# A change to a kernel

A Trainium2 kernel in Tile for eight cores. Each change is traced through the code before it is run; then its result is given, and at the end why.

## The reference

~~~python
import numpy as np
import jax
import jax.numpy as jnp
def _softmax(x, axis=-1):
    return jax.nn.softmax(x, axis=axis)
def _gelu(x):
    return jax.nn.gelu(x, approximate=True)
def _silu(x):
    return jax.nn.silu(x)
def _sigmoid(x):
    return jax.nn.sigmoid(x)
def _layernorm(x, axis=-1, eps=1e-05):
    m = jnp.mean(x, axis=axis, keepdims=True)
    v = jnp.var(x, axis=axis, keepdims=True)
    return (x - m) / jnp.sqrt(v + eps)
def _scatter_add(tgt, idx, src, axis=0):
    return tgt.at[idx].add(src)
def _segment_sum(src, seg, n):
    return jax.ops.segment_sum(src, seg, n)
kernel_name = 'mk_cond_resid_d1_seqx_r2_45fdf4'
def setup_float32(seed: int=0):
    np.random.seed(seed)
    _w = jnp.asarray
    def _rec_inputs():
        import jax
        import jax.numpy as jnp
        _rk = jax.random.key(0)
        x = -0.000125 + 0.9999 * jax.random.normal(jax.random.fold_in(_rk, 1), (32, 512, 512), jnp.float32)
        _lenS = 512 - jax.random.randint(jax.random.fold_in(_rk, 7), (32,), 0, max(1, 512 // 4) + 1, jnp.int32)
        _lenS2 = 512 - jax.random.randint(jax.random.fold_in(_rk, 8), (32,), 0, max(1, 512 // 4) + 1, jnp.int32)
        cond_1024 = -0.00493535 + 1.00056 * jax.random.normal(jax.random.fold_in(_rk, 11), (32, 512), jnp.float32)
        return (x, cond_1024)
    x, cond_1024 = _rec_inputs()
    def _L0_cond_setup():
        import jax, jax.numpy as jnp
        import numpy as np
        import math
        N, T, D, H = (64, 256, 512, 512)
        key = jax.random.key(0)
        k1, k2, k3, k4 = jax.random.split(key, 4)
        x = jax.random.normal(k1, (N, T, D), dtype=jnp.float32)
        h0 = jax.random.normal(k2, (N, H), dtype=jnp.float32)
        Wx = jax.random.normal(k3, (D, 4 * H), dtype=jnp.float32) / math.sqrt(D)
        Wh = jax.random.normal(k4, (H, 4 * H), dtype=jnp.float32) / math.sqrt(H)
        b = jnp.zeros((4 * H,), dtype=jnp.float32)
        return {'x': x, 'h0': h0, 'Wx': Wx, 'Wh': Wh, 'b': b}
    _L0_cond_all = _L0_cond_setup()
    _L0_cond_in = {k: v for k, v in _L0_cond_all.items() if k in ('Wx', 'Wh', 'b')}
    del _L0_cond_all
    return {'x': x, 'cond_1024': cond_1024, 'L0_cond_Wx': _L0_cond_in['Wx'], 'L0_cond_Wh': _L0_cond_in['Wh'], 'L0_cond_b': _L0_cond_in['b']}
def reference_float32(x, cond_1024, L0_cond_Wx, L0_cond_Wh, L0_cond_b):
    import jax
    import jax.numpy as jnp
    def _L0_cond_ref(x, h0, Wx, Wh, b):
        import jax, jax.numpy as jnp
        import numpy as np
        import math
        N, T, D, H = (64, 256, 512, 512)
        Hdim = h0.shape[1]
        c0 = jnp.zeros_like(h0)
        xW = jnp.einsum('ntd,dk->tnk', x, Wx) + b
        def step(carry, xw_t):
            prev_h, prev_c = carry
            a = xw_t + prev_h @ Wh
            i = jax.nn.sigmoid(a[:, :Hdim])
            f = jax.nn.sigmoid(a[:, Hdim:2 * Hdim])
            o = jax.nn.sigmoid(a[:, 2 * Hdim:3 * Hdim])
            g = jnp.tanh(a[:, 3 * Hdim:])
            next_c = f * prev_c + i * g
            next_h = o * jnp.tanh(next_c)
            return ((next_h, next_c), next_h)
        _, hs = jax.lax.scan(step, (h0, c0), xW)
        return jnp.transpose(hs, (1, 0, 2))
    x = x + _L0_cond_ref(x, cond_1024, L0_cond_Wx, L0_cond_Wh, L0_cond_b)
    return x
_drawn_inputs = setup_float32
def setup_float32(seed=0):
    import zlib
    import numpy as np
    out = dict(_drawn_inputs(seed))
    spreads = {'L0_cond_b': (0.0, 0.1)}
    factors = {}
    for name, (base, spread) in spreads.items():
        noise = np.random.default_rng([zlib.crc32(name.encode()), seed]).standard_normal(out[name].shape)
        drawn = base * np.exp(spread * noise) if base else spread * noise
        out[name] = jnp.asarray(drawn.astype(out[name].dtype))
    for name, factor in factors.items():
        out[name] = (out[name] * factor).astype(out[name].dtype)
    return out
def setup_inputs():
    return {k: jnp.asarray(v).astype(jnp.bfloat16) for k, v in setup_float32(0).items()}
def reference(**inputs):
    out = reference_float32(**{k: v.astype(jnp.float32) for k, v in inputs.items()})
    return jax.tree.map(lambda v: v.astype(jnp.bfloat16), out)
~~~

## The kernel

This version passes the check below.

~~~python
from contextlib import ExitStack
import concourse.bass as bass
from concourse import mybir
from concourse.masks import make_identity
BF = mybir.dt.bfloat16
F32 = mybir.dt.float32
AF = mybir.ActivationFunctionType
OP = mybir.AluOpType
ET = mybir.EngineType
GROUPS = [[0], [1, 2], [3]]
CHUNK_GROUP = {j: g for g, js in enumerate(GROUPS) for j in js}
GATE = [2, 0, 1, 3]
SB = 16
XB = 32
def input_shard_spec():
    b = ("core_a", "core_b", "hbm")
    return {"x": (b, None, None), "cond_1024": (b, None)}
def plan(T, queues):
    P, ODUE, GAP = 26.7, 400, 200
    arrive = {(0, k): 0.0 for k in range(4)}
    free = {"PE": 0.0, "ACT": 0.0, "DVE": 0.0}
    left, pend, wait, done, log = {}, [], [], {}, []
    hold_bank, reads = {}, {}
    low = {"ACT": [], "DVE": []}
    queues = [list(q) for q in queues]
    def add(t):
        for j in range(4):
            g = CHUNK_GROUP[j]
            for k in range(4):
                for s in range(4):
                    key = ("o" if s == 0 else "a", t, g)
                    left[key] = left.get(key, 0) + 1
                    pend.append((t * 1e5 + g * GAP + (ODUE if s == 0 else 0), k, t, j, s, key))
        pend.sort()
    add(0)
    steps = 1
    def put(q):
        _, _, dur, task = q.pop(0)
        log.append((free["PE"], ("fill", task)))
        if task[0] == "tr":
            e, h = ("ACT", 158) if task[1] == "x" else ("DVE", 203)
            low[e].append((free["PE"] + dur + 205, h, ("low",) + task[1:]))
        free["PE"] += dur
    def room(q):
        return q and q[0][0] < steps and (q[0][3][0] != "tr" or len(low["ACT"]) + len(low["DVE"]) < 2)
    while True:
        best = None
        for x in pend:
            a = arrive.get((x[2], x[1]))
            if a is None or reads.get(x[5][2], 0):
                continue
            m = max(free["PE"], a, hold_bank.get(x[5][2], 0))
            if best is None or m < best[1] - 1e-9:
                best = ("PE", m, x)
        cand = [best] if best else []
        for e in ("ACT", "DVE"):
            ws = [w for w in wait if w[0] == e]
            m = 1e30
            if ws:
                m = min(max(free[e], w[1]) for w in ws)
                cand.append((e, m, min((w for w in ws if max(free[e], w[1]) <= m + 1e-9), key=lambda w: w[2])))
            if low[e]:
                r, h, task = low[e][0]
                if max(free[e], r) + h <= m:
                    cand.append((e, max(free[e], r), (e, r, h, task)))
        if not cand:
            break
        e, m, x = min(cand, key=lambda c: c[1])
        if e == "PE":
            for q in queues:
                while room(q) and m - free["PE"] >= 0.6 * q[0][2]:
                    put(q)
            m = max(m, free["PE"])
            pend.remove(x)
            free["PE"] = m + P
            _, k, t, j, s, key = x
            log.append((m, ("mm", t, j, s, k)))
            left[key] -= 1
            if left[key] == 0:
                reads[key[2]] = reads.get(key[2], 0) + 1
                wait.append(("ACT", m + 200, t * 1e5 + (0 if key[0] == "a" else 300), ("sig",) + key))
            if steps < T and t == steps - 1 and k == 3:
                add(steps)
                steps += 1
                for q in queues:
                    while room(q) and q[0][1] < steps:
                        put(q)
        elif x[3][0] == "low":
            low[e].pop(0)
            log.append((m, x[3]))
            free[e] = m + x[2]
        else:
            wait.remove(x)
            kind, z, t, g = x[3]
            js = GROUPS[g]
            n = 4 * len(js)
            log.append((m, x[3]))
            if kind == "sig":
                reads[g] -= 1
                h = 51 + (3 * n if z == "a" else n) / 1.2
                hold_bank[g] = m + h + 174
                if z == "a":
                    wait.append(("DVE", m + h + 152, t * 1e5 + 1, ("op1", z, t, g)))
                else:
                    done["o", t, g] = m + h + 152
            elif kind == "op1":
                h = 69 + 2 * n / 0.96
                wait.append(("DVE", m + h + 127, t * 1e5 + 0.5, ("op2", z, t, g)))
            elif kind == "op2":
                h = 69 + n / 0.96
                wait.append(("ACT", m + h + 128, t * 1e5, ("tanh", z, t, g)))
            elif kind == "tanh":
                h = 93 + n / 1.2
                done["t", t, g] = m + h + 142
            else:
                h = 69 + n / 0.96
                for j in js:
                    arrive[t + 1, j] = m + h + 149
            free[e] = m + h
            if kind in ("sig", "tanh") and ("o", t, g) in done and ("t", t, g) in done:
                wait.append(("DVE", max(done.pop(("o", t, g)), done.pop(("t", t, g))), t * 1e5, ("h", z, t, g)))
    rest = [("fill", f[3]) for q in queues for f in q]
    return [y for _, _, y in sorted((a, i, y) for i, (a, y) in enumerate(log))], rest
def kernel(tc, ins, outs):
    nc = tc.nc
    x, cond, Wx, Wh, bvec = (ins[k] for k in ("x", "cond_1024", "L0_cond_Wx", "L0_cond_Wh", "L0_cond_b"))
    out = outs[0]
    B, T, D = x.shape
    NX = T // XB
    with ExitStack() as es:
        cp = es.enter_context(tc.tile_pool(name="const", bufs=1))
        wp = es.enter_context(tc.tile_pool(name="work", bufs=3))
        op = es.enter_context(tc.tile_pool(name="outp", bufs=3))
        gp = es.enter_context(tc.tile_pool(name="gates", bufs=2, space=bass.MemoryType.PSUM))
        tp = es.enter_context(tc.tile_pool(name="tps", bufs=2, space=bass.MemoryType.PSUM))
        wx = cp.tile([128, 4, 2048], BF, name="wx")
        wh = cp.tile([128, 4, 2048], BF, name="wh")
        xn = cp.tile([128, NX, 512], BF, name="xn")
        xT = [cp.tile([128, 4, XB, 4], BF, name=f"xT{i}") for i in range(NX)]
        h0 = cp.tile([128, 4, 4], BF, name="h0")
        hist = [cp.tile([128, 4, XB, 4], BF, name=f"hist{i}") for i in range(NX)]
        ident = cp.tile([128, 128], BF, name="ident")
        biasT = cp.tile([128, 128], BF, name="biasT")
        c0 = cp.tile([4, 512], BF, name="c0")
        def load_x(i):
            nc.sync.dma_start(out=xn[:, i], in_=x[:, i * XB:(i + 1) * XB, :].rearrange("b t d -> t b d"))
        load_x(0)
        for k in range(4):
            nc.sync.dma_start(out=wx[:, k], in_=Wx[k * 128:(k + 1) * 128, :])
        nc.scalar.dma_start(out=c0[:], in_=cond[:, :])
        nc.gpsimd.memset(biasT[:], 0.0)
        for s in range(4):
            nc.scalar.dma_start(out=biasT[s * 4:(s + 1) * 4, :], in_=bvec[GATE[s] * 512:(GATE[s] + 1) * 512].rearrange("(j m) -> j m", m=128))
        for k in range(4):
            nc.scalar.dma_start(out=wh[:, k], in_=Wh[k * 128:(k + 1) * 128, :])
        for i in range(1, NX):
            load_x(i)
        make_identity(nc, ident[:])
        inds = []
        for gi, js in enumerate(GROUPS):
            nj = len(js)
            ind = cp.tile([128, SB, 4, nj, 4], BF, name=f"ind{gi}")
            for a, j in enumerate(js):
                src = ident[:, j:j + 13:4].unsqueeze(1).unsqueeze(3).to_broadcast([128, SB, 4, 4])
                nc.vector.tensor_copy(out=ind[:, :, :, a, :], in_=src)
            nc.vector.tensor_scalar_mul(ind[:, :, 3], ind[:, :, 3], 2.0)
            inds.append(ind)
        for k in range(4):
            nc.vector.tensor_scalar_mul(wx[:, k, 1536:2048], wx[:, k, 1536:2048], 2.0)
        for k in range(4):
            nc.vector.tensor_scalar_mul(wh[:, k, 1536:2048], wh[:, k, 1536:2048], 2.0)
        for k in range(4):
            pt = tp.tile([128, 128], BF, name="pt")
            nc.tensor.transpose(pt[:, 0:4], c0[:, k * 128:(k + 1) * 128], ident[:4, :4])
            nc.vector.tensor_copy(out=h0[:, k, :], in_=pt[:, 0:4])
        pts = {}
        def transpose(z, i, k):
            pts[z, i, k] = tp.tile([128, 128], BF, name="pt")
            src = xn[:, i, k * 128:(k + 1) * 128] if z == "x" else hist[i][:, k].rearrange("p t b -> p (t b)")
            nc.tensor.transpose(pts[z, i, k][:], src, ident[:])
        ys = {}
        def finish(z, i, k):
            pt = pts.pop((z, i, k))
            if z == "x":
                nc.scalar.copy(xT[i][:, k], pt[:].rearrange("p (t b) -> p t b", b=4))
                return
            if k == 0:
                ys[i] = op.tile([128, 512], BF, name="y")
            y = ys[i]
            nc.vector.tensor_tensor(out=y[:, k * 128:(k + 1) * 128], in0=pt[:], in1=xn[:, i, k * 128:(k + 1) * 128], op=OP.add)
            if k == 3:
                every = op.tile([128, 8, 512], BF, name="every")
                with tc.collective(replica_groups=[list(range(8))], shared_outs=[every[:]], sems=1) as cc:
                    (recv,) = cc.sems
                    cc.remote_dma_broadcast_einops(every[:], y[:], remote_sem=recv, repeat="R p f -> S p R f")
                    cc.wait_inc(recv, 16, acquire=[every[:]])
                for r in range(8):
                    q = nc.scalar if i == NX - 1 and r % 2 else nc.sync
                    q.dma_start(out=out[r * B:(r + 1) * B, i * XB:(i + 1) * XB, :].rearrange("b t d -> t b d"), in_=every[:, r])
        for k in range(4):
            transpose("x", 0, k)
            finish("x", 0, k)
        S, TH, UV = {}, {}, {}
        for gi, js in enumerate(GROUPS):
            n = 4 * len(js)
            s = wp.tile([128, 5 * n], F32, name=f"S{gi}")
            nc.vector.memset(s[:, 4 * n:5 * n], 0.5)
            S[0, gi] = s
        blocks = {}
        def psum(bk, gi):
            if (bk, gi) not in blocks:
                blocks[bk, gi] = gp.tile([128, SB, 4, len(GROUPS[gi]), 4], F32, name=f"ps{gi}")
            return blocks[bk, gi]
        def fill_list(bk):
            r = []
            for gi, js in enumerate(GROUPS):
                w = 4 // len(js)
                r += [("bias", bk, gi, t) for t in range(0, SB, w)]
                r += [("x", bk, gi, s, a, k) for s in range(4) for a in range(len(js)) for k in range(4)]
            return r
        def fill(f):
            bk, gi = f[1], f[2]
            ps = psum(bk, gi)
            js = GROUPS[gi]
            if f[0] == "bias":
                t, w = f[3], 4 // len(js)
                nc.tensor.matmul(ps[:, t:t + w], biasT[:], inds[gi][:, t:t + w], start=(t == 0), stop=False, skip_group_check=True)
            else:
                s, a, k = f[3:]
                col = GATE[s] * 512 + js[a] * 128
                nc.tensor.matmul(ps[:, :, s, a, :], wx[:, k, col:col + 128], xT[bk * SB // XB][:, k, bk * SB % XB:bk * SB % XB + SB, :],
                                 start=False, stop=False, skip_group_check=True)
        def mm(t, j, s, k):
            gi = CHUNK_GROUP[j]
            a = GROUPS[gi].index(j)
            col = GATE[s] * 512 + j * 128
            nc.tensor.matmul(psum(t // SB, gi)[:, t % SB, s, a, :], wh[:, k, col:col + 128], hist[(t - 1) // XB][:, k, (t - 1) % XB] if t else h0[:, k],
                             start=False, stop=(k == 3), skip_group_check=True)
        def step(kind, z, t, gi):
            js = GROUPS[gi]
            nj = len(js)
            n = 4 * nj
            s = S[t, gi]
            if kind == "sig":
                ps = psum(t // SB, gi)
                if z == "a":
                    nc.scalar.activation(s[:, n:4 * n], ps[:, t % SB, 1:4], AF.Sigmoid)
                else:
                    nc.scalar.activation(s[:, 0:n], ps[:, t % SB, 0], AF.Sigmoid)
            elif kind == "op1":
                UV[gi] = wp.tile([128, 2 * n], F32, name=f"uv{gi}")
                nc.vector.scalar_tensor_tensor(UV[gi][:], s[:, 3 * n:5 * n], 0.5, s[:, n:3 * n], OP.subtract, OP.mult)
            elif kind == "op2":
                S[t + 1, gi] = wp.tile([128, 5 * n], F32, name=f"S{gi}")
                nc.vector.scalar_tensor_tensor(S[t + 1, gi][:, 4 * n:5 * n], UV[gi][:, 0:n], 0.5, UV[gi][:, n:2 * n], OP.add, OP.add)
            elif kind == "tanh":
                TH[gi] = wp.tile([128, n], F32, name=f"th{gi}")
                nc.scalar.activation(TH[gi][:], S[t + 1, gi][:, 4 * n:5 * n], AF.Tanh, bias=-1.0, scale=2.0)
            else:
                nc.vector.tensor_tensor(out=hist[t // XB][:, js[0]:js[0] + nj, t % XB], in0=s[:, 0:n], in1=TH[gi][:], op=OP.mult)
        NB = T // SB
        fills = []
        for bk in range(1, NB):
            fl = fill_list(bk)
            for i, f in enumerate(fl):
                fills.append(((bk - 1) * SB + 1, (bk - 1) * SB + 2 + (i * (SB - 3)) // len(fl), 53.4, f))
        trs = [((i - 2) * XB + 6 * k, (i - 2) * XB + 6 * k + 6, 107, ("tr", "x", i, k)) for i in range(1, NX) for k in range(4)]
        trs += [((i + 1) * XB + 3 + 6 * k, (i + 1) * XB + 9 + 6 * k, 107, ("tr", "y", i, k)) for i in range(NX) for k in range(4)]
        trs.sort()
        with tc.manual_schedule(engines={ET.PE, ET.Activation, ET.DVE}):
            for f in fill_list(0):
                fill(f)
            order, rest = plan(T, [fills, trs])
            for task in order:
                if task[0] == "fill":
                    (transpose if task[1][0] == "tr" else fill)(*(task[1][1:] if task[1][0] == "tr" else task[1:]))
                elif task[0] == "mm":
                    mm(*task[1:])
                elif task[0] == "low":
                    finish(*task[1:])
                else:
                    step(*task)
            for _, f in rest:
                transpose(*f[1:])
                finish(*f[1:])
~~~

## The check

Each version is built for the chip and then run in the instruction-level simulator with its race detector on. The run must end, and the outputs must be finite and agree with the reference within bounds. A version can fail by a data race, a semaphore race, a deadlock, NaN or inf, wrong values, a read of memory that it has not written, or a refusal by the build. The simulator fills memory that was never written with NaN and refuses most reads of bytes that still belong to an earlier tile. Tile gives a tile its slot at its first write; tiles of one tag take their slots in the order in which the code first writes them, while other ready work may be reordered; a deadlock over slots is found when the kernel is built.

## Change 1, to the kernel above

~~~diff
--- before.py
+++ after.py
@@ -7,119 +7,161 @@
 AF = mybir.ActivationFunctionType
 OP = mybir.AluOpType
 ET = mybir.EngineType
-GROUPS = [[0], [1, 2], [3]]
-CHUNK_GROUP = {j: g for g, js in enumerate(GROUPS) for j in js}
 GATE = [2, 0, 1, 3]
-SB = 16
+CB = 32
+WIN = CB // 4
 XB = 32
+ORDER = [
+    (0.5140, -1), (0.6030, 10), (0.6038, 6), (0.6847, 26), (0.6915, 14), (0.7910, 9), (0.8450, 15), (0.9115, 5),
+    (0.9322, 11), (0.9747, 7), (0.9749, 8), (0.9758, 4), (0.9773, 13), (0.9891, 16), (0.9915, 12), (1.0018, 3),
+    (1.0366, 0), (1.1933, 25), (1.1956, 27), (1.2505, 24), (1.2992, 1), (1.3007, 2), (1.3008, 22), (1.3010, 21),
+    (1.3091, 23), (1.3173, 20), (1.4497, 30), (1.4587, 28), (1.4597, 29), (1.4604, -1), (1.4711, 31), (1.5068, -1),
+    (1.5703, -1), (1.5712, 19), (1.5934, 17), (1.6000, 18), (1.6000, -1),
+]
 def input_shard_spec():
     b = ("core_a", "core_b", "hbm")
     return {"x": (b, None, None), "cond_1024": (b, None)}
-def plan(T, queues):
-    P, ODUE, GAP = 26.7, 400, 200
+def block_of(t, j):
+    e = WIN * (j + 1)
+    return (0, 0) if t < e else (1 + (t - e) // CB, e + (t - e) // CB * CB)
+def plan(T, fills, trs):
+    P, N, L = 26.7, 4, 1e30
+    seq = []
+    for t in range(T):
+        for pos, e in ORDER:
+            if t == 0 and e >= 0 and e % 4 < 3:
+                pos = -1 + 0.1 * (e % 4) + 0.01 * (e // 16) + 0.001 * (e // 4 % 4)
+            seq.append((t + pos, t, e))
+    seq.sort()
     arrive = {(0, k): 0.0 for k in range(4)}
-    free = {"PE": 0.0, "ACT": 0.0, "DVE": 0.0}
-    left, pend, wait, done, log = {}, [], [], {}, []
-    hold_bank, reads = {}, {}
+    c_at = {(0, g): 0.0 for g in range(4)}
+    left, sig_end, o_at, th_at, a_at = {}, {}, {}, {}, {}
+    pe = act = dve = 0.0
+    wait = {"ACT": [], "DVE": []}
     low = {"ACT": [], "DVE": []}
-    queues = [list(q) for q in queues]
-    def add(t):
-        for j in range(4):
-            g = CHUNK_GROUP[j]
-            for k in range(4):
-                for s in range(4):
-                    key = ("o" if s == 0 else "a", t, g)
-                    left[key] = left.get(key, 0) + 1
-                    pend.append((t * 1e5 + g * GAP + (ODUE if s == 0 else 0), k, t, j, s, key))
-        pend.sort()
-    add(0)
-    steps = 1
-    def put(q):
-        _, _, dur, task = q.pop(0)
-        log.append((free["PE"], ("fill", task)))
+    log = []
+    fills, trs = list(fills), list(trs)
+    ip = 0
+    def bank_ready(t, o, g):
+        m = 0.0
+        for tt, oo in ((t, 1 - o), (t - 1, 0), (t - 1, 1)):
+            if tt >= 0 and left.get((tt, oo, g), 1) == 0:
+                e = sig_end.get((tt, oo, g))
+                if e is None:
+                    return None
+                m = max(m, e)
+        return m
+    def put(task):
+        nonlocal pe
+        log.append((pe, ("fill", task)))
+        d = 53.4
         if task[0] == "tr":
-            e, h = ("ACT", 158) if task[1] == "x" else ("DVE", 203)
-            low[e].append((free["PE"] + dur + 205, h, ("low",) + task[1:]))
-        free["PE"] += dur
-    def room(q):
-        return q and q[0][0] < steps and (q[0][3][0] != "tr" or len(low["ACT"]) + len(low["DVE"]) < 2)
+            d = 107
+            q, h = ("ACT", 158) if task[1] == "x" else ("DVE", 203)
+            low[q].append((pe + d + 205, h, ("low",) + task[1:]))
+        pe += d
+    def fill_ok(f, now):
+        if f[0] > tcur:
+            return False
+        e = f[0] - 1
+        return e < 0 or all(sig_end.get((e, o, (f[2][2] - 1) % 4), L) <= now + 30 for o in (0, 1))
+    tcur = 0
     while True:
-        best = None
-        for x in pend:
-            a = arrive.get((x[2], x[1]))
-            if a is None or reads.get(x[5][2], 0):
-                continue
-            m = max(free["PE"], a, hold_bank.get(x[5][2], 0))
-            if best is None or m < best[1] - 1e-9:
-                best = ("PE", m, x)
-        cand = [best] if best else []
-        for e in ("ACT", "DVE"):
-            ws = [w for w in wait if w[0] == e]
-            m = 1e30
-            if ws:
-                m = min(max(free[e], w[1]) for w in ws)
-                cand.append((e, m, min((w for w in ws if max(free[e], w[1]) <= m + 1e-9), key=lambda w: w[2])))
-            if low[e]:
-                r, h, task = low[e][0]
-                if max(free[e], r) + h <= m:
-                    cand.append((e, max(free[e], r), (e, r, h, task)))
+        cand = []
+        if ip < len(seq):
+            _, t, e = seq[ip]
+            if e < 0:
+                cand.append((pe, 0, "PE", None))
+            else:
+                a = arrive.get((t, e % 4))
+                if a is not None:
+                    r = bank_ready(t, e // 16, e // 4 % 4)
+                    if r is not None:
+                        cand.append((max(pe, a, r), 0, "PE", None))
+        for q, free in (("ACT", act), ("DVE", dve)):
+            m = L
+            if wait[q]:
+                w = min(wait[q], key=lambda w: (max(free, w[0]), w[0]))
+                m = max(free, w[0])
+                cand.append((m, 1, q, w))
+            if low[q]:
+                r, h, task = low[q][0]
+                if max(free, r) + h <= m:
+                    cand.append((max(free, r), 2, q, low[q][0]))
         if not cand:
             break
-        e, m, x = min(cand, key=lambda c: c[1])
-        if e == "PE":
-            for q in queues:
-                while room(q) and m - free["PE"] >= 0.6 * q[0][2]:
-                    put(q)
-            m = max(m, free["PE"])
-            pend.remove(x)
-            free["PE"] = m + P
-            _, k, t, j, s, key = x
-            log.append((m, ("mm", t, j, s, k)))
-            left[key] -= 1
-            if left[key] == 0:
-                reads[key[2]] = reads.get(key[2], 0) + 1
-                wait.append(("ACT", m + 200, t * 1e5 + (0 if key[0] == "a" else 300), ("sig",) + key))
-            if steps < T and t == steps - 1 and k == 3:
-                add(steps)
-                steps += 1
-                for q in queues:
-                    while room(q) and q[0][1] < steps:
-                        put(q)
-        elif x[3][0] == "low":
-            low[e].pop(0)
-            log.append((m, x[3]))
-            free[e] = m + x[2]
+        m, cls, q, x = min(cand, key=lambda c: c[:2])
+        if q == "PE":
+            _, t, e = seq[ip]
+            ip += 1
+            tcur = max(tcur, t)
+            if e < 0:
+                pe = m
+                npend = len(low["ACT"]) + len(low["DVE"])
+                if trs and trs[0][0] <= t and npend == 0:
+                    put(trs.pop(0)[2])
+                elif fills and fill_ok(fills[0], m):
+                    put(fills.pop(0)[2])
+                last = ip >= len(seq) or all(y[2] >= 0 or y[1] > t for y in seq[ip:ip + 40])
+                while last and fills and fills[0][1] <= t and fill_ok(fills[0], 1e29):
+                    put(fills.pop(0)[2])
+                continue
+            o, g = e // 16, e // 4 % 4
+            n = 1 if o else 3
+            for s in ((0,) if o else (1, 2, 3)):
+                log.append((m, ("mm", t, g, s, e % 4)))
+            pe = m + n * P
+            left[t, o, g] = left.get((t, o, g), 4) - 1
+            if left[t, o, g] == 0:
+                wait["ACT"].append((m + (n - 1) * P + 200, ("sig", o, t, g)))
+            continue
+        if cls == 2:
+            low[q].pop(0)
+            log.append((m, x[2]))
+            if q == "ACT":
+                act = m + x[1]
+            else:
+                dve = m + x[1]
+            continue
+        wait[q].remove(x)
+        log.append((m, x[1]))
+        kind, o, t, g = x[1]
+        if kind == "sig":
+            h = 51 + (1 if o else 3) * N / 1.2
+            sig_end[t, o, g] = m + h + 174
+            if o:
+                o_at[t, g] = m + h + 152
+            else:
+                a_at[t, g] = m + h + 152
+                if (t, g) in c_at:
+                    wait["DVE"].append((max(a_at[t, g], c_at[t, g]), ("op1", 0, t, g)))
+        elif kind == "op1":
+            h = 69 + 2 * N / 0.96
+            wait["DVE"].append((m + h + 127, ("op2", 0, t, g)))
+        elif kind == "op2":
+            h = 69 + N / 0.96
+            wait["ACT"].append((m + h + 135, ("tanh", 0, t, g)))
+        elif kind == "tanh":
+            h = 51 + N / 1.2
+            th_at[t, g] = m + h + 137
+        elif kind == "dup":
+            h = 51 + N / 1.2
+            c_at[t + 1, g] = m + h + 152
+            if (t + 1, g) in a_at:
+                wait["DVE"].append((max(a_at[t + 1, g], c_at[t + 1, g]), ("op1", 0, t + 1, g)))
         else:
-            wait.remove(x)
-            kind, z, t, g = x[3]
-            js = GROUPS[g]
-            n = 4 * len(js)
-            log.append((m, x[3]))
-            if kind == "sig":
-                reads[g] -= 1
-                h = 51 + (3 * n if z == "a" else n) / 1.2
-                hold_bank[g] = m + h + 174
-                if z == "a":
-                    wait.append(("DVE", m + h + 152, t * 1e5 + 1, ("op1", z, t, g)))
-                else:
-                    done["o", t, g] = m + h + 152
-            elif kind == "op1":
-                h = 69 + 2 * n / 0.96
-                wait.append(("DVE", m + h + 127, t * 1e5 + 0.5, ("op2", z, t, g)))
-            elif kind == "op2":
-                h = 69 + n / 0.96
-                wait.append(("ACT", m + h + 128, t * 1e5, ("tanh", z, t, g)))
-            elif kind == "tanh":
-                h = 93 + n / 1.2
-                done["t", t, g] = m + h + 142
-            else:
-                h = 69 + n / 0.96
-                for j in js:
-                    arrive[t + 1, j] = m + h + 149
-            free[e] = m + h
-            if kind in ("sig", "tanh") and ("o", t, g) in done and ("t", t, g) in done:
-                wait.append(("DVE", max(done.pop(("o", t, g)), done.pop(("t", t, g))), t * 1e5, ("h", z, t, g)))
-    rest = [("fill", f[3]) for q in queues for f in q]
+            h = 69 + N / 0.96
+            arrive[t + 1, g] = m + h + 149
+            if t + 1 < T:
+                wait["ACT"].append((m + h + 129, ("dup", 0, t, g)))
+        if q == "ACT":
+            act = m + h
+        else:
+            dve = m + h
+        if kind in ("sig", "tanh") and (t, g) in o_at and (t, g) in th_at:
+            wait["DVE"].append((max(o_at.pop((t, g)), th_at.pop((t, g))), ("h", 0, t, g)))
+    assert ip == len(seq) and not fills
+    rest = [y[2] for y in trs]
     return [y for _, _, y in sorted((a, i, y) for i, (a, y) in enumerate(log))], rest
 def kernel(tc, ins, outs):
     nc = tc.nc
@@ -127,150 +169,163 @@
     out = outs[0]
     B, T, D = x.shape
     NX = T // XB
+    oblocks = [(i * XB, XB) for i in range(NX - 1)]
+    for n in (16, 8, 4, 4):
+        oblocks.append((oblocks[-1][0] + oblocks[-1][1], n) if oblocks else (0, n))
     with ExitStack() as es:
         cp = es.enter_context(tc.tile_pool(name="const", bufs=1))
         wp = es.enter_context(tc.tile_pool(name="work", bufs=3))
         op = es.enter_context(tc.tile_pool(name="outp", bufs=3))
-        gp = es.enter_context(tc.tile_pool(name="gates", bufs=2, space=bass.MemoryType.PSUM))
-        tp = es.enter_context(tc.tile_pool(name="tps", bufs=2, space=bass.MemoryType.PSUM))
+        gp = es.enter_context(tc.tile_pool(name="gates", bufs=5, space=bass.MemoryType.PSUM))
+        qp = es.enter_context(tc.tile_pool(name="cells", bufs=1, space=bass.MemoryType.PSUM))
+        tp = es.enter_context(tc.tile_pool(name="tps", bufs=1, space=bass.MemoryType.PSUM))
         wx = cp.tile([128, 4, 2048], BF, name="wx")
         wh = cp.tile([128, 4, 2048], BF, name="wh")
         xn = cp.tile([128, NX, 512], BF, name="xn")
-        xT = [cp.tile([128, 4, XB, 4], BF, name=f"xT{i}") for i in range(NX)]
+        xo = cp.tile([64, 4, 512], BF, name="xo")
+        xT = cp.tile([128, 4, T * 4], BF, name="xT")
         h0 = cp.tile([128, 4, 4], BF, name="h0")
         hist = [cp.tile([128, 4, XB, 4], BF, name=f"hist{i}") for i in range(NX)]
         ident = cp.tile([128, 128], BF, name="ident")
         biasT = cp.tile([128, 128], BF, name="biasT")
         c0 = cp.tile([4, 512], BF, name="c0")
+        cells = [qp.tile([128, 2, 2, 4], F32, name=f"cells{i}") for i in range(2)]
         def load_x(i):
             nc.sync.dma_start(out=xn[:, i], in_=x[:, i * XB:(i + 1) * XB, :].rearrange("b t d -> t b d"))
         load_x(0)
-        for k in range(4):
-            nc.sync.dma_start(out=wx[:, k], in_=Wx[k * 128:(k + 1) * 128, :])
+        nc.gpsimd.memset(biasT[:], 0.0)
         nc.scalar.dma_start(out=c0[:], in_=cond[:, :])
-        nc.gpsimd.memset(biasT[:], 0.0)
         for s in range(4):
             nc.scalar.dma_start(out=biasT[s * 4:(s + 1) * 4, :], in_=bvec[GATE[s] * 512:(GATE[s] + 1) * 512].rearrange("(j m) -> j m", m=128))
         for k in range(4):
-            nc.scalar.dma_start(out=wh[:, k], in_=Wh[k * 128:(k + 1) * 128, :])
+            nc.sync.dma_start(out=wx[:, k], in_=Wx[k * 128:(k + 1) * 128, :])
+        for k in range(4):
+            nc.sync.dma_start(out=wh[:, k], in_=Wh[k * 128:(k + 1) * 128, :])
         for i in range(1, NX):
             load_x(i)
+        for i, (t0, n) in enumerate(oblocks[NX - 1:]):
+            nc.sync.dma_start(out=xo[:4 * n, i], in_=x[:, t0:t0 + n, :].rearrange("b t d -> t b d"))
         make_identity(nc, ident[:])
-        inds = []
-        for gi, js in enumerate(GROUPS):
-            nj = len(js)
-            ind = cp.tile([128, SB, 4, nj, 4], BF, name=f"ind{gi}")
-            for a, j in enumerate(js):
-                src = ident[:, j:j + 13:4].unsqueeze(1).unsqueeze(3).to_broadcast([128, SB, 4, 4])
-                nc.vector.tensor_copy(out=ind[:, :, :, a, :], in_=src)
-            nc.vector.tensor_scalar_mul(ind[:, :, 3], ind[:, :, 3], 2.0)
-            inds.append(ind)
-        for k in range(4):
-            nc.vector.tensor_scalar_mul(wx[:, k, 1536:2048], wx[:, k, 1536:2048], 2.0)
-        for k in range(4):
-            nc.vector.tensor_scalar_mul(wh[:, k, 1536:2048], wh[:, k, 1536:2048], 2.0)
-        for k in range(4):
-            pt = tp.tile([128, 128], BF, name="pt")
-            nc.tensor.transpose(pt[:, 0:4], c0[:, k * 128:(k + 1) * 128], ident[:4, :4])
-            nc.vector.tensor_copy(out=h0[:, k, :], in_=pt[:, 0:4])
+        ind = cp.tile([128, 4, 4, 4, 4], BF, name="ind")
+        for j in range(4):
+            nc.vector.tensor_copy(out=ind[:, j], in_=ident[:, j:j + 13:4].unsqueeze(1).unsqueeze(3).to_broadcast([128, 4, 4, 4]))
+        for j in range(4):
+            nc.vector.tensor_scalar_mul(ind[:, j, :, 3], ind[:, j, :, 3], 2.0)
         pts = {}
         def transpose(z, i, k):
-            pts[z, i, k] = tp.tile([128, 128], BF, name="pt")
-            src = xn[:, i, k * 128:(k + 1) * 128] if z == "x" else hist[i][:, k].rearrange("p t b -> p (t b)")
-            nc.tensor.transpose(pts[z, i, k][:], src, ident[:])
+            pt = pts[z, i, k] = tp.tile([128, 128], BF, name="pt")
+            if z == "x":
+                nc.tensor.transpose(pt[:], xn[:, i, k * 128:(k + 1) * 128], ident[:])
+            else:
+                t0, n = oblocks[i]
+                nc.tensor.transpose(pt[:4 * n], hist[t0 // XB][:, k, t0 % XB:t0 % XB + n].rearrange("p t b -> p (t b)"), ident[:])
         ys = {}
         def finish(z, i, k):
             pt = pts.pop((z, i, k))
             if z == "x":
-                nc.scalar.copy(xT[i][:, k], pt[:].rearrange("p (t b) -> p t b", b=4))
+                nc.scalar.copy(xT[:, k, i * XB * 4:(i + 1) * XB * 4], pt[:])
                 return
+            t0, n = oblocks[i]
             if k == 0:
-                ys[i] = op.tile([128, 512], BF, name="y")
+                ys[i] = op.tile([4 * n, 512], BF, name=f"y{n}")
             y = ys[i]
-            nc.vector.tensor_tensor(out=y[:, k * 128:(k + 1) * 128], in0=pt[:], in1=xn[:, i, k * 128:(k + 1) * 128], op=OP.add)
-            if k == 3:
-                every = op.tile([128, 8, 512], BF, name="every")
-                with tc.collective(replica_groups=[list(range(8))], shared_outs=[every[:]], sems=1) as cc:
-                    (recv,) = cc.sems
-                    cc.remote_dma_broadcast_einops(every[:], y[:], remote_sem=recv, repeat="R p f -> S p R f")
-                    cc.wait_inc(recv, 16, acquire=[every[:]])
+            xs = xn[:, i] if n == XB else xo[:4 * n, i - NX + 1]
+            nc.vector.tensor_tensor(out=y[:, k * 128:(k + 1) * 128], in0=pt[:4 * n], in1=xs[:, k * 128:(k + 1) * 128], op=OP.add)
+            if k < 3:
+                return
+            every = op.tile([4 * n, 8, 512], BF, name=f"every{n}")
+            with tc.collective(replica_groups=[list(range(8))], shared_outs=[every[:]], sems=1) as cc:
+                (recv,) = cc.sems
+                cc.remote_dma_broadcast_einops(every[:], y[:], remote_sem=recv, repeat="R p f -> S p R f")
+                cc.wait_inc(recv, 16, acquire=[every[:]])
+            late = t0 + n == T
+            if n < 8:
+                for t in range(n):
+                    q = nc.scalar if late and t % 2 else nc.sync
+                    q.dma_start(out=out[:, t0 + t, :].rearrange("(r b) d -> b r d", b=B), in_=every[t * B:(t + 1) * B])
+            else:
                 for r in range(8):
-                    q = nc.scalar if i == NX - 1 and r % 2 else nc.sync
-                    q.dma_start(out=out[r * B:(r + 1) * B, i * XB:(i + 1) * XB, :].rearrange("b t d -> t b d"), in_=every[:, r])
+                    q = nc.sync
+                    q.dma_start(out=out[r * B:(r + 1) * B, t0:t0 + n, :].rearrange("b t d -> t b d"), in_=every[:, r])
+        for k in range(4):
+            pt = tp.tile([128, 128], BF, name="pt")
+            nc.tensor.transpose(pt[:, 0:4], c0[:, k * 128:(k + 1) * 128], ident[:4, :4])
+            nc.vector.tensor_copy(out=h0[:, k, :], in_=pt[:, 0:4])
         for k in range(4):
             transpose("x", 0, k)
             finish("x", 0, k)
-        S, TH, UV = {}, {}, {}
-        for gi, js in enumerate(GROUPS):
-            n = 4 * len(js)
-            s = wp.tile([128, 5 * n], F32, name=f"S{gi}")
-            nc.vector.memset(s[:, 4 * n:5 * n], 0.5)
-            S[0, gi] = s
+        S, UV = {}, {}
+        for g in range(4):
+            S[0, g] = wp.tile([128, 20], F32, name=f"S{g}")
+            nc.vector.memset(S[0, g][:, 16:20], 0.5)
+        for k in range(4):
+            nc.vector.tensor_scalar_mul(wx[:, k, 1536:2048], wx[:, k, 1536:2048], 2.0)
+        for k in range(4):
+            nc.vector.tensor_scalar_mul(wh[:, k, 1536:2048], wh[:, k, 1536:2048], 2.0)
         blocks = {}
-        def psum(bk, gi):
-            if (bk, gi) not in blocks:
-                blocks[bk, gi] = gp.tile([128, SB, 4, len(GROUPS[gi]), 4], F32, name=f"ps{gi}")
-            return blocks[bk, gi]
-        def fill_list(bk):
-            r = []
-            for gi, js in enumerate(GROUPS):
-                w = 4 // len(js)
-                r += [("bias", bk, gi, t) for t in range(0, SB, w)]
-                r += [("x", bk, gi, s, a, k) for s in range(4) for a in range(len(js)) for k in range(4)]
+        def psum(b, j):
+            if (b, j) not in blocks:
+                blocks[b, j] = gp.tile([128, CB, 4, 4], F32, name="ps")
+            return blocks[b, j]
+        def span(b, j):
+            t0 = 0 if b == 0 else WIN * (j + 1) + CB * (b - 1)
+            return t0, min(T, WIN * (j + 1) + CB * b)
+        def pieces(b, j):
+            t0, t1 = span(b, j)
+            r = [("bias", b, j, t, min(t + 4, t1)) for t in range(t0, t1, 4)]
+            r += [("x", b, j, t, min(t + 16, t1), k, s) for t in range(t0, t1, 16) for k in range(4) for s in range(4)]
             return r
         def fill(f):
-            bk, gi = f[1], f[2]
-            ps = psum(bk, gi)
-            js = GROUPS[gi]
-            if f[0] == "bias":
-                t, w = f[3], 4 // len(js)
-                nc.tensor.matmul(ps[:, t:t + w], biasT[:], inds[gi][:, t:t + w], start=(t == 0), stop=False, skip_group_check=True)
-            else:
-                s, a, k = f[3:]
-                col = GATE[s] * 512 + js[a] * 128
-                nc.tensor.matmul(ps[:, :, s, a, :], wx[:, k, col:col + 128], xT[bk * SB // XB][:, k, bk * SB % XB:bk * SB % XB + SB, :],
+            kind, b, j, t, t1 = f[:5]
+            t0 = span(b, j)[0]
+            ps = psum(b, j)[:, t - t0:t1 - t0]
+            if kind == "bias":
+                nc.tensor.matmul(ps, biasT[:], ind[:, j, :t1 - t], start=(t == t0), stop=False, skip_group_check=True)
+            else:
+                k, s = f[5:]
+                col = GATE[s] * 512 + j * 128
+                nc.tensor.matmul(ps[:, :, s], wx[:, k, col:col + 128], xT[:, k, t * 4:t1 * 4].rearrange("p (t b) -> p t b", b=4),
                                  start=False, stop=False, skip_group_check=True)
         def mm(t, j, s, k):
-            gi = CHUNK_GROUP[j]
-            a = GROUPS[gi].index(j)
+            b, t0 = block_of(t, j)
             col = GATE[s] * 512 + j * 128
-            nc.tensor.matmul(psum(t // SB, gi)[:, t % SB, s, a, :], wh[:, k, col:col + 128], hist[(t - 1) // XB][:, k, (t - 1) % XB] if t else h0[:, k],
+            nc.tensor.matmul(psum(b, j)[:, t - t0, s, :], wh[:, k, col:col + 128], hist[(t - 1) // XB][:, k, (t - 1) % XB] if t else h0[:, k],
                              start=False, stop=(k == 3), skip_group_check=True)
-        def step(kind, z, t, gi):
-            js = GROUPS[gi]
-            nj = len(js)
-            n = 4 * nj
-            s = S[t, gi]
+        def step(kind, o, t, g):
+            cell, th = cells[g % 2][:, g // 2, 0], cells[g % 2][:, g // 2, 1]
+            s = S[t, g]
             if kind == "sig":
-                ps = psum(t // SB, gi)
-                if z == "a":
-                    nc.scalar.activation(s[:, n:4 * n], ps[:, t % SB, 1:4], AF.Sigmoid)
+                b, t0 = block_of(t, g)
+                ps = psum(b, g)[:, t - t0]
+                if o:
+                    nc.scalar.activation(s[:, 0:4], ps[:, 0], AF.Sigmoid)
                 else:
-                    nc.scalar.activation(s[:, 0:n], ps[:, t % SB, 0], AF.Sigmoid)
+                    nc.scalar.activation(s[:, 4:16], ps[:, 1:4], AF.Sigmoid)
+                    S[t + 1, g] = wp.tile([128, 20], F32, name=f"S{g}")
             elif kind == "op1":
-                UV[gi] = wp.tile([128, 2 * n], F32, name=f"uv{gi}")
-                nc.vector.scalar_tensor_tensor(UV[gi][:], s[:, 3 * n:5 * n], 0.5, s[:, n:3 * n], OP.subtract, OP.mult)
+                UV[g] = wp.tile([128, 8], F32, name=f"uv{g}")
+                nc.vector.scalar_tensor_tensor(UV[g][:], s[:, 12:20], 0.5, s[:, 4:12], OP.subtract, OP.mult)
             elif kind == "op2":
-                S[t + 1, gi] = wp.tile([128, 5 * n], F32, name=f"S{gi}")
-                nc.vector.scalar_tensor_tensor(S[t + 1, gi][:, 4 * n:5 * n], UV[gi][:, 0:n], 0.5, UV[gi][:, n:2 * n], OP.add, OP.add)
+                nc.vector.scalar_tensor_tensor(cell, UV[g][:, 0:4], 0.5, UV[g][:, 4:8], OP.add, OP.add)
             elif kind == "tanh":
-                TH[gi] = wp.tile([128, n], F32, name=f"th{gi}")
-                nc.scalar.activation(TH[gi][:], S[t + 1, gi][:, 4 * n:5 * n], AF.Tanh, bias=-1.0, scale=2.0)
-            else:
-                nc.vector.tensor_tensor(out=hist[t // XB][:, js[0]:js[0] + nj, t % XB], in0=s[:, 0:n], in1=TH[gi][:], op=OP.mult)
-        NB = T // SB
+                nc.scalar.activation(th, cell, AF.Tanh, bias=-1.0, scale=2.0)
+            elif kind == "dup":
+                nc.scalar.copy(S[t + 1, g][:, 16:20], cell)
+            else:
+                nc.vector.tensor_tensor(out=hist[t // XB][:, g, t % XB], in0=s[:, 0:4], in1=th, op=OP.mult)
         fills = []
-        for bk in range(1, NB):
-            fl = fill_list(bk)
-            for i, f in enumerate(fl):
-                fills.append(((bk - 1) * SB + 1, (bk - 1) * SB + 2 + (i * (SB - 3)) // len(fl), 53.4, f))
-        trs = [((i - 2) * XB + 6 * k, (i - 2) * XB + 6 * k + 6, 107, ("tr", "x", i, k)) for i in range(1, NX) for k in range(4)]
-        trs += [((i + 1) * XB + 3 + 6 * k, (i + 1) * XB + 9 + 6 * k, 107, ("tr", "y", i, k)) for i in range(NX) for k in range(4)]
+        for w in range(T // WIN - 1):
+            b, j = block_of((w + 1) * WIN, w % 4)[0], w % 4
+            fl = pieces(b, j)
+            fills += [(w * WIN, w * WIN + int((i + 1) * 7.7 / len(fl)), f) for i, f in enumerate(fl)]
+        trs = [(32 * i - 46 + 3 * k if i > 1 else 0, 0, ("tr", "x", i, k)) for i in range(1, NX) for k in range(4)]
+        trs += [(t0 + n + (3 * k if n == XB else 0), 0, ("tr", "y", i, k)) for i, (t0, n) in enumerate(oblocks) for k in range(4)]
         trs.sort()
         with tc.manual_schedule(engines={ET.PE, ET.Activation, ET.DVE}):
-            for f in fill_list(0):
+            init = [pieces(0, j) for j in range(4)]
+            for f in sorted((f for fl in init for f in fl), key=lambda f: (f[0], f[5] if f[0] == "x" else 0)):
                 fill(f)
-            order, rest = plan(T, [fills, trs])
+            order, rest = plan(T, fills, trs)
             for task in order:
                 if task[0] == "fill":
                     (transpose if task[1][0] == "tr" else fill)(*(task[1][1:] if task[1][0] == "tr" else task[1:]))
@@ -280,6 +335,6 @@
                     finish(*task[1:])
                 else:
                     step(*task)
-            for _, f in rest:
+            for f in rest:
                 transpose(*f[1:])
                 finish(*f[1:])
~~~

### Trace

1. Hunks in order.
 (a) Constants: `GROUPS` goes; `CB = 32`, `WIN = 8` and a static PE order `ORDER` (32 entries with e>=0, five with e=-1) arrive.
 (b) `plan` is rewritten: `seq` sorted by `t + pos`; `bank_ready`, `fill_ok`, `put`, a new `dup` stage, `trs` gated by `trs[0][0] <= t`.
 (c) Pools: gates `bufs=5` with one tag `ps`, new PSUM pool `cells` (two tiles), tps `bufs=1`; `xo`, one large `xT`, one `ind`.
 (d) Load order, `transpose`/`finish` over `oblocks`, tags `y{n}` and `every{n}`, output DMAs per time step for n<8.
 (e) `S` allocated at "sig", the cell and tanh held in PSUM, `dup` copying the cell back.
 (f) Per-chunk staggered blocks, `fills`, new trigger steps in `trs`, changed tail loop.

2. PSUM space. `ps` is 32*4*4*4 = 2048 bytes, one bank, five slots; cells0 and cells1 take a bank each; `pt` takes one. 5+2+1 = 8 banks, which is all there are. It fits.

3. SBUF space, in bytes per partition. Const: wx, wh, xn, xT and hist at 16384 each = 81920; xo 4096; ident, biasT, c0, h0 and ind 2080; total 88096. Outp: four `every` tags * 3 * 8192 = 98304, four `y` tags * 3 * 1024 = 12288. Sum 198688, plus about 1.5 KB of work tiles. The usable size is about 212992. It fits.

4. Do the block slots turn over safely? First writes go (0,0)…(0,3), then (1,0) at w=0 in slot five. w=1 gives `block_of(16,1)` = (1,16), which needs the slot of (0,0), last read by sig at t=7. `fill_ok` has f[0]=8, e=7, chunk (1-1)%4=0: exactly that sig. w=4: (2,40) for j=0 needs (0,3), ending at t=31; e=31, chunk 3. Last, w=62: `block_of(504,2)` = (16,504), span 504..512. Closed by `(f[2][2] - 1) % 4`.

5. Can `assert ip == len(seq) and not fills` fire? Due steps run to 8w+7, and the last idle entry of that step flushes everything due. By then chunk inputs of the step have arrived, so the sigs of 8w-1 are logged. w=62 is emptied by t=503. Static mm order never mixes two steps: mm positions span 0.6030 to 1.6000, less than 1. It holds.

6. Accumulation. The first bias matmul of a block has `start=(t == t0)`, which clears the bank's bits; later bias pieces overwrite where bits are clear, then x and mm add. The Trainium skill's PSUM page describes this idiom for one bank. `init` sorts "bias" before "x", so it holds for the first four blocks too. `ind[:, j]` selects identity rows j, j+4, j+8, j+12, matching `biasT[s * 4 + j]`.

7. Cells. op2 writes fp32 into PSUM from DVE, tanh reads and writes PSUM on ACT, and `h` has one PSUM input (`th`). All are legal. Chunks g and g+2 share a bank across two engines; Tile orders same-bank pairs within a tensor. `dup(t)` precedes `op1(t+1)`, hence `op2(t+1)`, so the cell is not overwritten early. S[t+1,g] is created at sig a(t), before dup(t) and either sig of t+1. S[512,g] is allocated and never accessed; nothing printed reads it.

8. Is `xT` written before the x fills? For i=2 triggers are 18, 21, 24, 27. The first piece needing t>=64 belongs to t0=40 (w=4, steps 32–39), in its second half, around step 36. For i=1, triggers 0, needed near step 4 (w=0, piece [24,40]). At up to several transposes per step there is room, provided ACT finds a gap for the 158 ns copy; about 900 ns of ACT work in a step near 2000 ns leaves one.

9. Is `hist` fully written before the y transpose reads it? `trs += [(t0 + n + (3 * k if n == XB else 0), ...)]` gives y block 0, k=0 the trigger 32. It reads `hist[0][:, 0, 0:32]`, including t=31 of chunk 0. The test is `trs[0][0] <= t`, where t belongs to the idle entry. `ORDER` contains `(0.5140, -1)`. For t=32 this entry sorts at 32.514.

10. What of step 31 precedes 32.514? Its entries sort at 31+pos: 19 at 32.5712, 17 at 32.5934, 18 at 32.6000. These are e//16=1, g=0, k=3, 1, 2: the o-gate matmuls of chunk 0 at t=31. All three sit after 32.514. So `left[31,1,0]` is still 3 at that entry, sig o(31,0) has not been queued, and `h` for (31, chunk 0) cannot have been logged.

11. Does another gate hold that transpose back? The only other one is `npend == 0`. The preceding trs entries are x block 2 at steps 18–27, and x block 3 starts at 50; so the head is y block 0, k=0, and the ACT copy from step 27 is done. `put` logs it at `pe`; the three later matmuls are logged at `pe` or later, and `h` hundreds of ns after. The sort by time keeps that order.

12. Effect. In code order the transpose comes before the write to `hist[0][:, 0, 31]`. Tile derives dependencies from code order, so the later `h` becomes a write after a read: no race and no wait that would fix it. PE reads four columns, t=31 times four batch rows, that no instruction has written; hist is a const tile with its own memory. The NaN fill would flow through the transpose into `pt`. k=1 at 35 and later are safe. The same holds for every later block's k=0, and short blocks risk it likewise.

13. Remaining places. `xo[:4*n, i - NX + 1]` is loaded for all four short blocks before use. `every[t * B:(t + 1) * B]` is [4, 8, 512], matching "b r d". The tail `for f in rest` receives ("tr","y",i,k) and strips one element. No further fault.

14. Weighing. Space, block slots, accumulation and the cell hand-over close. The certain fault, fixed by the static order, is the y transpose of block 0, chunk 0, placed in the idle entry at 32.514 before h(31, 0) is emitted. It is a read of never-written bytes; it may show itself as the NaN that fills them. Forecast: failure by unwritten read.

Verdict before the run: it reads memory that it has not written, or goes out of bounds (chance of passing: 6 in 100).

### Result

The version produced NaN or inf.

~~~text
concourse.bass_interp.WorkerFailure: Worker process crashed during simulation: 1 (exit code 1), 2 (exit code 1), 3 (exit code 1), 4 (exit code 1), 5 (exit code 1), 6 (exit code 1), 7 (exit code 1), 8 (exit code 1)
Worker 1 raised bass_rust.NonfiniteError: pt_3715 has 512 nan elements, 3.125%
(The other workers' errors are in this exception's `raised`, and on stderr.)
~~~

## Trying a fix

Steps 9 to 12 found it: `pt_3715` holds 512 NaN of 128 * 128 elements, 3.125%: four rows, one time step of a 32-step block, by 128 columns. All y triggers need one step more, short blocks included; `ORDER` and `plan` can stay.

~~~diff
--- before.py
+++ after.py
@@ -320,5 +320,5 @@
             fills += [(w * WIN, w * WIN + int((i + 1) * 7.7 / len(fl)), f) for i, f in enumerate(fl)]
         trs = [(32 * i - 46 + 3 * k if i > 1 else 0, 0, ("tr", "x", i, k)) for i in range(1, NX) for k in range(4)]
-        trs += [(t0 + n + (3 * k if n == XB else 0), 0, ("tr", "y", i, k)) for i, (t0, n) in enumerate(oblocks) for k in range(4)]
+        trs += [(t0 + n + 1 + (3 * k if n == XB else 0), 0, ("tr", "y", i, k)) for i, (t0, n) in enumerate(oblocks) for k in range(4)]
         trs.sort()
         with tc.manual_schedule(engines={ET.PE, ET.Activation, ET.DVE}):
~~~

Block 0 now becomes eligible at 33.514. Step 32 matmuls reading all four chunks stand before that entry, and each waits for `arrive`, so every `h` of step 31 is logged first. Short blocks become eligible at 497, 505, 509 and 513; whatever does not fit goes to `rest` in order. No tile or space total changes. The remaining risk is a later fault hidden by the NaN, for instance in the short-block output. Chance of passing: 88 in 100.

The patched version passed the check.

The run confirms that the shifted triggers remove the NaN, though not on a chip, where the patched version was not run. The patch cures the fault and keeps the change. It gives up one step of overlap that most y triggers could have kept. "All y triggers need one step more, short blocks included" is false: k=1 to 3 were safe, and the block at 508, with trigger 512, already fell to `rest`.

## Why change 1 failed

The rule comes from the code and from the way that Tile takes dependencies: a transpose may be placed only after the `h` of its newest column in code order, because a later `h` counts as a write after the read. The first kernel had a margin of three steps in `(i + 1) * XB + 3 + 6 * k`.

On a chip (not run) the same program order would transpose stale SBUF bytes into `y`, giving wrong outputs at t=31, chunk 0: harm, not only an objection.

The trace in hindsight. The real cause was reached; steps 9 and 10 decided it.

Step 12 is false in "The same holds for every later block's k=0": the block at t0=508 has trigger 512, beyond the last t of 511, so it falls to `rest`, after every `h`.

Step 8's "room" for the x transposes and step 11's finished copy were estimates. The patched version keeps those lines, so its pass settles the first for the simulator, along with the space, slot and cell hand-over checks. The failing run bears out the second: held back by `npend`, the transpose would have waited for the next idle entry of t=32, at 33.4604, after `h` for (31, 0). The runs showed no second fault.

To carry over. When a static engine order lets a step's last matmuls run past the start of the next step, compare each consumer's trigger position with the positions of the final matmuls feeding its newest input, since code order is what Tile enforces.
